# A change to a kernel

A Trainium2 kernel in raw Bass. Each change is traced through the code before it is run; then its result is given, and at the end why.

## The inputs

From the reference program:

~~~python
kernel_name = 'mk_xattn_ffn_d2_seqx_r4_8f4743'
~~~

The reference program's inputs, by name, type and shape:

~~~text
x: float32 [4, 1024, 256]
ctx_1024: float32 [4, 77, 256]
mask_BxSxS2_ik0: int32 [4, 1024, 77]
L0_xattn_Wq: float32 [256, 256]
L0_xattn_bq: float32 [256]
L0_xattn_Wk: float32 [256, 256]
L0_xattn_bk: float32 [256]
L0_xattn_Wv: float32 [256, 256]
L0_xattn_bv: float32 [256]
L0_xattn_Wo: float32 [256, 256]
L0_xattn_bo: float32 [256]
L0_ffn_W1: float32 [256, 1024]
L0_ffn_b1: float32 [1024]
L0_ffn_quantum_phases: float32 [1024]
L0_ffn_quantum_weights_real: float32 [1024]
L0_ffn_quantum_weights_imag: float32 [1024]
L0_ffn_W2: float32 [1024, 256]
L0_ffn_b2: float32 [256]
L1_xattn_W_kv: float32 [256, 512]
L1_xattn_b_kv: float32 [512]
L1_xattn_W_q: float32 [256, 256]
L1_xattn_b_q: float32 [256]
L1_xattn_W_o: float32 [256, 256]
L1_xattn_b_o: float32 [256]
L1_ffn_w_gate: float32 [704, 256]
L1_ffn_w_up: float32 [704, 256]
L1_ffn_w_down: float32 [256, 704]
~~~

## The kernel

This version passes the check below. Parts that the changes do not touch are left out, as marked.

~~~python
from contextlib import ExitStack
import concourse.bass as bass
from concourse import mybir
P = 128
ALU = mybir.AluOpType
ACT = mybir.ActivationFunctionType
AX = mybir.AxisListType
F32 = mybir.dt.float32
BF16 = mybir.dt.bfloat16
I32 = mybir.dt.int32
F32R = mybir.dt.float32r
B, S, D, KV = 4, 1024, 256, 77
H, HD = 16, 16
FF0, FF1 = 1024, 704
KC = D // P
R = S // P
T = B * R
HK = H * KV
NCH = -(-HK // P)
HKP = NCH * P
CH = [c * P // KV for c in range(NCH)]
NJ = 3
VW = HD + 1
QB = 16
V_SLOTS = [(c, h, max(CH[c], 8 * h), min(CH[c] + NJ, 8 * h + 8)) for c in range(NCH) for h in range(KC)
# ... lines 26 to 34 left out
ATT_FIRST, ATT_LAST, ATT_LOOP_FROM, ATT_LOOP_TO = -3, T + 2, 5, T - 3
# ... lines 36 to 42 left out
def valid(t, n=T):
    return not isinstance(t, int) or 0 <= t < n
def wait(eng, sem, count):
    if not isinstance(count, int) or count > 0:
        eng.wait_ge(sem, count)
# ... lines 48 to 52 left out
def build(nc, x_in, ctx_in, mask_in, att0_in, att1_in, w1_in, w2_in, w4_in, cols_in, rows_in,
          blockmask_in, headmask_in, ident_in, out):
    with ExitStack() as ctx:
        def sb(name, shape, dt=F32):
            return ctx.enter_context(nc.sbuf_tensor(name, shape, dt))
        def sem(name):
            return ctx.enter_context(nc.semaphore(name))
        x = sb("x", [P, T, D])
# ... lines 61 to 66 left out
        ctxT = sb("ctxT", [P, KC, B * KV])
        wat = [sb(f"wat{l}", [P, KC, 4 * D]) for l in range(2)]
        vblk = sb("vblk", [P, B, NCH * NJ * VW])
# ... lines 70 to 73 left out
        in_xa, in_x0, in_x, in_w1, in_mask, in_ffn, in_w4 = (
            sem(n) for n in ("in_xa", "in_x0", "in_x", "in_w1", "in_mask", "in_ffn", "in_w4"))
        w_high, w_split, w4_max, w4_scale, w4_inv, w4_scaled, w4_val, w4_exp, w4_pow, w4_sum, w4_round = (
            sem(n) for n in ("w_high", "w_split", "w4_max", "w4_scale", "w4_inv", "w4_scaled", "w4_val", "w4_exp",
# ... lines 78 to 81 left out
        with ExitStack() as early:
# ... lines 83 to 87 left out
            with ExitStack() as keys:
                own(keys, "kblk0", [P, 2, B, KC, 8 * KV], F32R)
                own(keys, "wo0", [P, 2, KC, D], F32R)
                attention(nc, sem, 0, g)
            ffn_sine(nc, sem, g)
        with ExitStack() as keys:
            own(keys, "kblk1", [P, 2, B, KC, 8 * KV], F32R)
            own(keys, "wo1", [P, 2, KC, D], F32R)
            attention(nc, sem, 1, g)
        own(ctx, "wgu", [P, 2, KC, 2 * FF1], F32R)
        own(ctx, "wdT", [P, NF1, D])
        ffn_fp4(nc, sem, g)
class Context:
    def __init__(self, nc, sem, g, l, ctx, psK, psVT, psV):
        self.nc, self.g, self.l, self.psK, self.psVT, self.psV = nc, g, l, psK, psVT, psV
        self.k_mm, self.k_high, self.k_low, self.vT_mm, self.vT_ready, self.v_mm, self.vblk_done = (
            sem(f"b{l}_{n}") for n in ("k_mm", "k_high", "k_low", "vT_mm", "vT_ready", "v_mm", "vblk_done"))
        self.bias_mm, self.bias_done, self.wo_high, self.first_keys, self.more_keys = (
            sem(f"b{l}_{n}") for n in ("bias_mm", "bias_done", "wo_high", "first_keys", "more_keys"))
        self.kTs = ctx.enter_context(nc.sbuf_tensor(f"b{l}_kTs", [P, 2, KC, B * KV], F32R))
        self.vT = ctx.enter_context(nc.sbuf_tensor(f"b{l}_vT", [P, KC, B, 3 * KV], F32))
    def key_products(self, pe):
        nc, l, ctxT, wat = self.nc, self.l, self.g["ctxT"], self.g["wat"][self.l]
        for h in range(KC):
            for k in range(KC):
                mm = nc.tensor.matmul(self.psK[h][:, 0:B * KV], wat[:, k, D + h * P:D + (h + 1) * P], ctxT[:, k, :],
                                      start=(k == 0), stop=(k == KC - 1))
            mm.then_inc(self.k_mm, 1)
    def value_products(self, pe):
        nc, l, ctxT, wat, cols = self.nc, self.l, self.g["ctxT"], self.g["wat"][self.l], self.g["cols"]
        for h in range(KC):
            for k in range(KC):
                mm = nc.tensor.matmul(self.psVT[h][:, 0:B * KV], wat[:, k, 3 * D + h * P:3 * D + (h + 1) * P],
                                      ctxT[:, k, :], start=(k == 0), stop=(k == KC - 1))
            mm.then_inc(self.vT_mm, 1)
        for k in range(KC):
            mm = nc.tensor.matmul(self.psV[1][:, 0:D],
                                  cols[:, C_BV + 2 * l + k:C_BV + 2 * l + k + 1].broadcast_to([P, P]),
                                  wat[:, k, 2 * D:3 * D], start=(k == 0), stop=(k == KC - 1))
        mm.then_inc(self.bias_mm, 1)
    def value_transposes(self, pe):
        pe.wait_ge(self.vT_ready, KC)
# ... lines 130 to 140 stand in the diff
        bk = C_BK + 2 * self.l
        for h in range(KC):
            act.wait_ge(self.k_mm, h + 1)
            self.nc.scalar.activation(self.kTs[:, 0, h, :], self.psK[h][:, 0:B * KV], ACT.Identity,
                                      bias=self.g["cols"][:, bk + h:bk + h + 1]).then_inc(self.k_high, 1)
    def value_copies(self, act):
        for h in range(KC):
            act.wait_ge(self.vT_mm, h + 1)
            self.nc.scalar.copy(self.vT[:, h].rearrange("p b (r k) -> p b r k", r=3),
                                self.psVT[h][:, 0:B * KV].rearrange("p (b k) -> p b k", b=B).unsqueeze(2)
                                .broadcast_to([P, B, 3, KV])).then_inc(self.vT_ready, 1)
    def projection_high(self, act):
        self.nc.scalar.copy(self.g[f"wo{self.l}"][:, 0], self.g["wat"][self.l][:, :, 2 * D:3 * D]).then_inc(self.wo_high, 1)
    def head_block(self, b, n):
        return (self.g[f"kblk{self.l}"][:, :, b, :, n * KV:(n + 1) * KV],
                self.kTs[:, :, :, b * KV:(b + 1) * KV].bitcast(F32), self.g["headmask"][:, n:n + 1])
    def first_keys_on_scalar(self, act):
        act.wait_ge(self.k_low, KC)
        for n in range(DVE_KEYS, 8):
            dst, src, mask = self.head_block(0, n)
            self.nc.scalar.activation(dst, src, ACT.Copy, scale=mask).then_inc(self.first_keys, 1)
    def first_keys_on_vector(self, dve):
        dve.wait_ge(self.k_low, KC)
        for n in range(DVE_KEYS):
            dst, src, mask = self.head_block(0, n)
            self.nc.vector.tensor_scalar(dst, src, mask, None, ALU.mult).then_inc(self.first_keys, 1)
    def later_keys(self, act, n):
        dst, src, mask = self.head_block(1 + n // 8, n % 8)
        self.nc.scalar.activation(dst, src, ACT.Copy, scale=mask).then_inc(self.more_keys, 1)
    def key_lows(self, dve):
        bk = C_BK + 2 * self.l
        for h in range(KC):
            dve.wait_ge(self.k_high, h + 1)
            self.nc.vector.scalar_tensor_tensor(self.kTs[:, 1, h, :], self.psK[h][:, 0:B * KV],
                                                self.g["cols"][:, bk + h:bk + h + 1],
                                                self.kTs[:, 0, h, :].bitcast(F32), ALU.add, ALU.subtract
                                                ).then_inc(self.k_low, 1)
    def bias_row(self, dve):
        l, rows = self.l, self.g["rows"]
        dve.wait_ge(self.bias_mm, 1)
        self.nc.vector.tensor_tensor(rows[:, 2 * l, :], rows[:, 2 * l, :], self.psV[1][:, 0:D],
                                     ALU.add).then_inc(self.bias_done, 1)
    def projection_low(self, dve):
        l, g = self.l, self.g
        dve.wait_ge(self.wo_high, 1)
        self.nc.vector.tensor_tensor(g[f"wo{l}"][:, 1], g["wat"][l][:, :, 2 * D:3 * D], g[f"wo{l}"][:, 0].bitcast(F32),
                                     ALU.subtract)
    def values(self, dve):
        nc, l, g = self.nc, self.l, self.g
        vb = g["vblk"][:].rearrange("p b (n w) -> p b n w", w=VW)
        if l == 0:
            nc.vector.tensor_copy(vb[:, :, :, HD:VW],
                                  g["blockmask"][:, :].unsqueeze(1).unsqueeze(3).broadcast_to([P, B, NCH * NJ, 1]))
        for n, (c, h, h0, h1) in enumerate(V_SLOTS):
            dve.wait_ge(self.v_mm, n + 1)
# ... lines 196 to 202 stand in the diff
class Inputs:
    def __init__(self, nc, sem, g, ctx):
        self.nc, self.g = nc, g
        self.in_cols, self.in_const, self.in_ctx, self.in_wk, self.in_w0, self.ang_link, self.ang_ready, self.sin_ready = (
            sem(n) for n in ("in_cols", "in_const", "in_ctx", "in_wk", "in_w0", "ang_link", "ang_ready", "sin_ready"))
        self.expo_set = sem("expo_set")
        self.ang = ctx.enter_context(nc.sbuf_tensor("ang", [P, 4, 16], F32))
        self.linked = 0
    def loads(self, sp):
        g, x, wat = self.g, self.g["x"], self.g["wat"]
        xv = g["x_in"].rearrange("b (p r) d -> b p r d", r=R)
        w0 = g["att0_in"].rearrange("(k p) n -> p k n", p=P)
        sp.dma_start(g["ctxT"][:], g["ctx_in"].rearrange("(k p) n -> p k n", p=P)).then_inc(self.in_ctx, 16)
        sp.dma_start(wat[0][:, :, D:2 * D], w0[:, :, D:2 * D]).then_inc(self.in_wk, 16)
        sp.dma_start(x[:, 0:2, :], xv[0][:, 0:2, :]).then_inc(g["in_xa"], 16)
        sp.dma_start(wat[0][:, :, 0:D], w0[:, :, 0:D]).then_inc(self.in_w0, 16)
        sp.dma_start(wat[0][:, :, 2 * D:4 * D], w0[:, :, 2 * D:4 * D]).then_inc(self.in_w0, 16)
        sp.dma_start(x[:, 2:R, :], xv[0][:, 2:R, :]).then_inc(g["in_x0"], 16)
        for b in range(1, B):
            sp.dma_start(x[:, b * R:(b + 1) * R, :], xv[b]).then_inc(g["in_x"], 16)
        for n, name in enumerate(("w1_in", "w2_in")):
            sp.dma_start(g["w4"][:, n * KC * FF0:(n + 1) * KC * FF0].rearrange("p (k n) -> p k n",
                                                                             n=g[name].shape[1]),
                         g[name].rearrange("(k p) n -> p k n", p=P)).then_inc(g["in_ffn"], 16)
        sp.dma_start(wat[1][:], g["att1_in"].rearrange("(k p) n -> p k n", p=P)).then_inc(g["in_w1"], 16)
    def constants(self, act):
        g = self.g
        act.dma_start(g["cols"][:], g["cols_in"]).then_inc(self.in_cols, 16)
        for dst, src in ((g["ident"], "ident_in"), (g["headmask"], "headmask_in"), (g["rows"], "rows_in"),
# ... lines 232 to 274 left out
def w_high_parts(nc, act, g, n):
    src, high, _ = w_quarter(g, n)
    act.wait_ge(g["in_ffn"], 32)
    nc.scalar.copy(high, src).then_inc(g["w_high"], 1)
def w_low_parts(nc, dve, g, n):
    src, high, low = w_quarter(g, n)
    dve.wait_ge(g["w_high"], n + 1)
    nc.vector.tensor_tensor(low, src, high.bitcast(F32), ALU.subtract).then_inc(g["w_split"], 1)
def w_quarter(g, n):
    width = KC * FF0 // 2
    dst, half = g[("w1", "w2")[n // 2]], n % 2
    parts = [dst[:, part].rearrange("p k n -> p (k n)")[:, half * width:(half + 1) * width] for part in range(2)]
    return g["w4"][:, n * width:(n + 1) * width], parts[0], parts[1]
# ... lines 288 to 327 left out
def attention(nc, sem, l, g):
    x, ident, identb, cols, rows, expo = (g[n] for n in ("x", "ident", "identb", "cols", "rows", "expo"))
    wat, kblk, vblk = g["wat"][l], g[f"kblk{l}"], g["vblk"]
    scale = float(HD) ** -0.5
    ROW = 2 * l
    with ExitStack() as ctx:
        def sb(name, shape, dt=F32):
            return ctx.enter_context(nc.sbuf_tensor(f"a{l}_{name}", shape, dt))
        def ps(name, shape, dt=F32):
            return ctx.enter_context(nc.psum_tensor(f"a{l}_{name}", shape, dt))
        def sm(name):
            return sem(f"a{l}_{name}")
        st = sb("st", [P, 2, 6])
        mv = sb("mv", [P, 2, 2])
        rstd = sb("rstd", [P, 2, 1])
        xhat = sb("xhat", [P, 2, D])
        xTs = sb("xTs", [P, 2, KC * P])
        qTs = sb("qTs", [P, 2, 2, KC, P], F32R)
        mx = sb("mx", [P, 2, H])
        shifted = sb("shifted", [P, 2, HKP])
        prob = sb("prob", [P, 2, HKP])
        rden = sb("rden", [P, 2, H])
        on = sb("on", [P, 2, D])
        oTs = sb("oTs", [P, 2, 2, KC * P], F32R)
        if l:
            mask = sb("mask", [P, T * KV], I32)
            mb = sb("mb", [P, T * KV], BF16)
            mb_set = sm("mb_set")
        psS = [ps(f"psS{n}", [P, 512]) for n in range(3)]
        psT = [ps(f"psT{n}", [P, 512]) for n in range(2)]
        psO = ps("psO", [P, 512])
        psQ = ps("psQ", [P, 512])
        psY = ps("psY", [P, 512])
        pad_set, st_set, mv_ready, ve_set, rstd_ready, xhat_ready, bias_added = (sm(n) for n in (
            "pad_set", "st_set", "mv_ready", "ve_set", "rstd_ready", "xhat_ready", "bias_added"))
        xT_mm, xT_copied, q_mm, q_high, score_mm, mx_set, shifted_ready, prob_mm, prob_ready = (sm(n) for n in (
            "xT_mm", "xT_copied", "q_mm", "q_high", "score_mm", "mx_set", "shifted_ready", "prob_mm", "prob_ready"))
        q_low, oT_low, wo = sm("q_low"), sm("oT_low"), g[f"wo{l}"]
        pv_mm, rden_set, on_ready, oT_mm, oT_high, y_mm, x_done = (sm(n) for n in (
            "pv_mm", "rden_set", "on_ready", "oT_mm", "oT_high", "y_mm", "x_done"))
        FIRST, LAST, LOOP_FROM, LOOP_TO = ATT_FIRST, ATT_LAST, ATT_LOOP_FROM, ATT_LOOP_TO
# ... lines 369 to 377 stand in the diff
            @block.vector
            def _(dve):
                def outputs(t, u):
                    wait(dve, pv_mm, t + 1)
                    o = psO[:, 0:H * VW].rearrange("p (h w) -> p h w", w=VW)
                    nc.vector.reciprocal(rden[:, u, :].unsqueeze(2), o[:, :, HD:VW]).then_inc(rden_set, 1)
                    wait(dve, rden_set, t + 1)
                    wait(dve, oT_mm, t - 1)
                    nc.vector.tensor_tensor(on[:, u, :].rearrange("p (h d) -> p h d", d=HD), o[:, :, 0:HD],
                                            rden[:, u, :].unsqueeze(2).broadcast_to([P, H, HD]),
                                            ALU.mult).then_inc(on_ready, 1)
                def row_max(t, u, n):
                    h0, h1 = SCORE_BANKS[n]
                    wait(dve, score_mm, 3 * t + n + 1)
                    nc.vector.tensor_reduce(mx[:, u, h0:h1],
                                            psS[n][:, 0:(h1 - h0) * KV].rearrange("p (h k) -> p h k", k=KV),
                                            AX.X, ALU.max).then_inc(mx_set, 1)
                def shift(t, u, n):
                    h0, h1 = SCORE_BANKS[n]
                    wait(dve, mx_set, 3 * t + n + 1)
                    if n == 0:
                        wait(dve, prob_mm, 3 * (t - 1))
                    nc.vector.tensor_tensor(
                        shifted[:, u, h0 * KV:h1 * KV].rearrange("p (h k) -> p h k", k=KV),
                        psS[n][:, 0:(h1 - h0) * KV].rearrange("p (h k) -> p h k", k=KV),
                        mx[:, u, h0:h1].unsqueeze(2).broadcast_to([P, h1 - h0, KV]),
                        ALU.subtract).then_inc(shifted_ready, 1)
                def residual(t):
                    wait(dve, y_mm, t + 1)
                    wait(dve, bias_added, t + 1)
                    nc.vector.tensor_tensor(x[:, t, :], x[:, t, :], psY[:, 0:D], ALU.add).then_inc(x_done, 1)
# ... lines 409 to 413 left out
                def step(i, u):
# ... lines 415 to 422 left out
                    if valid(i - 2):
                        wait(dve, oT_high, i - 1)
                        nc.vector.tensor_tensor(oTs[:, u, 1, :], psY[:, 0:KC * P], oTs[:, u, 0, :].bitcast(F32),
# ... lines 426 to 428 left out
                        shift(i, u, 2)
                    if piece_of(i) is not None:
                        if piece_of(i) == 0:
                            dve.wait_ge(g["in_w4"], 16)
                        w4_scales(nc, dve, g, piece_of(i), u, 0)
                    if l == 0 and i + 3 == 0:
                        dve.wait_ge(g["in_xa"], 16)
                    if l == 0 and i + 3 == 2:
                        dve.wait_ge(g["in_x0"], 16)
                    if l == 0 and i + 3 == R:
                        dve.wait_ge(g["in_x"], 16 * (B - 1))
                    if valid(i + 3):
                        nc.vector.bn_stats(st[:, v, :], x[:, i + 3, :]).then_inc(st_set, 1)
                        wait(dve, st_set, i + 4)
                    if piece_of(i) is not None:
                        w4_scales(nc, dve, g, piece_of(i), u, 1)
                    if valid(i + 1):
                        wait(dve, q_high, i + 2)
                        for k in range(KC):
                            last = nc.vector.scalar_tensor_tensor(
                                qTs[:, v, 1, k, :], psQ[:, k * P:(k + 1) * P],
                                cols[:, C_BQ + 2 * l + k:C_BQ + 2 * l + k + 1], qTs[:, v, 0, k, :].bitcast(F32),
                                ALU.add, ALU.subtract)
                        last.then_inc(q_low, 1)
                    if piece_of(i) is not None:
                        w4_scales(nc, dve, g, piece_of(i), u, 2)
                    if valid(i + 2):
                        normalise(i + 2, u)
                    if piece_of(i) is not None:
# ... lines 458 to 465 stand in the diff
                        w4_powers(nc, dve, g, piece_of(i), u)
                nc.vector.memset(shifted[:, 0, HK:HKP], 0.0).then_inc(pad_set, 1)
                nc.vector.memset(shifted[:, 1, HK:HKP], 0.0).then_inc(pad_set, 1)
                def masks(b):
                    part = slice(b * R * KV, (b + 1) * R * KV)
                    if b == 0:
                        dve.wait_ge(g["in_mask"], 16 * B)
                    nc.vector.tensor_scalar(mb[:, part], mask[:, part], 0.0, MASKED, ALU.is_equal, ALU.mult
                                            ).then_inc(mb_set, 1)
                if inputs:
                    inputs.angles(dve)
                step(-3, 1)
                context.key_lows(dve)
                step(-2, 0)
                if inputs:
                    dve.wait_ge(inputs.in_const, 16 * 4)
                context.first_keys_on_vector(dve)
                context.bias_row(dve)
# ... lines 484 to 495 stand in the diff
            if l == 0:
                @block.sync
                def _(sp):
                    inputs.loads(sp)
                    sp.wait_ge(g["w_split"], 4)
                    sp.dma_start(g["w4"][:], g["w4_in"]).then_inc(g["in_w4"], 16)
            if l:
                @block.sync
                def _(sp):
                    for b in range(B):
                        sp.dma_start(mask[:, b * R * KV:(b + 1) * R * KV],
                                     g["mask_in"][b].rearrange("(p r) k -> p (r k)", r=R)).then_inc(g["in_mask"], 16)
            @block.gpsimd
            def _(pool):
                def step(i, u):
                    t = i + 3
                    if piece_of(i) is not None:
                        w4_scale_up(nc, pool, g, piece_of(i), u)
                    if valid(t):
                        v = 1 - u
                        wait(pool, mv_ready, t + 1)
                        nc.gpsimd.tensor_tensor(rstd[:, v, :], mv[:, v, 1:2], expo[:, 1:2], ALU.add).then_inc(ve_set, 1)
                        wait(pool, ve_set, t + 1)
                        nc.gpsimd.tensor_tensor(rstd[:, v, :], rstd[:, v, :], expo[:, 0:1], ALU.pow
                                                ).then_inc(rstd_ready, 1)
                    if valid(t - 1):
                        wait(pool, xhat_ready, t)
                        if t == 1:
                            pool.wait_ge(context.bias_done, 1)
                        nc.gpsimd.tensor_tensor(x[:, t - 1, :], x[:, t - 1, :], rows[:, ROW, :], ALU.add
                                                ).then_inc(bias_added, 1)
                    if piece_of(i) is not None:
                        w4_rounding(nc, pool, g, piece_of(i), u)
                if inputs:
                    inputs.fill(pool)
                for i in range(FIRST, LAST):
                    step(i, i % 2)
            @block.scalar
            def _(act):
                def step(i, u):
                    v = 1 - u
                    if valid(i + 1):
                        t = i + 1
                        wait(act, xT_mm, t + 1)
                        wait(act, q_mm, t - 1)
                        nc.scalar.copy(xTs[:, v, :], psQ[:, 0:KC * P]).then_inc(xT_copied, 1)
                    if valid(i - 2):
                        t = i - 2
# ... lines 544 to 551 stand in the diff
                            wait(act, prob_mm, 3 * t + n + 1)
                            if n == 0:
                                wait(act, pv_mm, t - 1)
                            nc.scalar.activation(prob[:, v, c0 * P:c1 * P], psT[(3 * v + n) % 2][:, 0:(c1 - c0) * P],
                                                 ACT.Exp, scale=scale).then_inc(prob_ready, 1)
                        if n == 0 and valid(i + 1):
                            t = i + 1
                            wait(act, q_mm, t + 1)
                            wait(act, score_mm, 3 * (t - 1))
                            for k in range(KC):
                                last = nc.scalar.activation(qTs[:, v, 0, k, :], psQ[:, k * P:(k + 1) * P], ACT.Identity,
                                                            bias=cols[:, C_BQ + 2 * l + k:C_BQ + 2 * l + k + 1])
                            last.then_inc(q_high, 1)
                if inputs:
                    inputs.constants(act)
                    inputs.sines(act)
                    act.wait_ge(inputs.in_const, 16 * 4)
                if l:
                    act.wait_ge(g["in_w1"], 16)
                context.key_copies(act)
                context.first_keys_on_scalar(act)
# ... lines 573 to 581 stand in the diff
            @block.tensor
            def _(pe):
                def scores(t, u):
                    wait(pe, q_low, t + 1)
                    if t == 0:
                        pe.wait_ge(context.first_keys, 8)
                    elif t % R == 0:
                        pe.wait_ge(context.more_keys, 8 * (t // R))
                    if l and t % R == 0:
                        pe.wait_ge(mb_set, t // R + 1)
                    for n, (h0, h1) in enumerate(SCORE_BANKS):
                        wait(pe, shifted_ready, 3 * (t - 1) + n + 1)
                        if l:
                            nc.tensor.matmul(psS[n][:, 0:(h1 - h0) * KV].rearrange("p (h k) -> p h k", k=KV), identb[:],
                                             mb[:, t * KV:(t + 1) * KV].unsqueeze(1).broadcast_to([P, h1 - h0, KV]),
                                             start=True, stop=False, skip_group_check=True)
                        for k in range(KC):
                            a, b = max(h0, 8 * k), min(h1, 8 * k + 8)
                            if a < b:
                                for m, (p, r) in enumerate(((1, 0), (0, 1), (0, 0))):
                                    mm = nc.tensor.matmul(psS[n][:, (a - h0) * KV:(b - h0) * KV], qTs[:, u, p, k, :],
                                                          kblk[:, r, t // R, k, (a - 8 * k) * KV:(b - 8 * k) * KV],
                                                          start=(l == 0 and m == 0), stop=(m == 2),
                                                          skip_group_check=True)
                        mm.then_inc(score_mm, 1)
                def transpose_pair(dst, src, done):
                    for k in range(KC):
                        mm = nc.tensor.transpose(dst[:, k * P:(k + 1) * P], src[:, k * P:(k + 1) * P], ident[:])
                    mm.then_inc(done, 1)
                def queries(t, u):
                    if valid(t):
                        wait(pe, xT_copied, t + 1)
                        for h in range(KC):
                            for k in range(KC):
                                mm = nc.tensor.matmul(psQ[:, h * P:(h + 1) * P], wat[:, k, h * P:(h + 1) * P],
# ... lines 617 to 622 stand in the diff
                        scores(i, u)
                    if valid(i + 1):
                        t = i + 1
# ... lines 626 to 636 stand in the diff
                            if n == 0:
                                wait(pe, pad_set, 2)
                                wait(pe, shifted_ready, 3 * t + 3)
                            wait(pe, prob_ready, 3 * t + n - 1)
                            for c in range(c0, c1):
                                mm = nc.tensor.transpose(psT[(3 * v + n) % 2][:, (c - c0) * P:(c - c0 + 1) * P],
                                                         shifted[:, v, c * P:(c + 1) * P], ident[:])
                            mm.then_inc(prob_mm, 1)
                            if n == 0:
# ... lines 646 to 651 stand in the diff
                        terms = [(k, a, b) for k in range(KC) for a, b in ((1, 0), (0, 1), (0, 0))]
                        for m, (k, a, b) in enumerate(terms):
                            mm = nc.tensor.matmul(psY[:, 0:D], oTs[:, u, a, k * P:(k + 1) * P], wo[:, b, k, :],
                                                  start=(m == 0), stop=(m == len(terms) - 1))
                        mm.then_inc(y_mm, 1)
                    if valid(i - 1):
                        t = i - 1
                        wait(pe, on_ready, t)
                        if t == 0:
                            pe.wait_ge(context.vblk_done, len(V_SLOTS))
                        for c in range(NCH):
                            for n, (c0, _) in enumerate(EXP_GROUPS):
                                if c == c0:
                                    wait(pe, prob_ready, 3 * t + n + 1)
                            n = min(NJ, H - CH[c])
                            mm = nc.tensor.matmul(psO[:, CH[c] * VW:(CH[c] + n) * VW], prob[:, v, c * P:(c + 1) * P],
                                                  vblk[:, t // R, c * NJ * VW:(c * NJ + n) * VW],
                                                  start=(c == 0), stop=(c == NCH - 1), skip_group_check=True)
                        mm.then_inc(pv_mm, 1)
                if inputs:
                    pe.wait_ge(inputs.in_ctx, 16)
                    pe.wait_ge(inputs.in_wk, 16)
                else:
                    pe.wait_ge(g["in_w1"], 16)
                context.key_products(pe)
                if inputs:
                    pe.wait_ge(inputs.in_cols, 16)
                    pe.wait_ge(inputs.in_const, 16 * 4)
                    pe.wait_ge(inputs.in_w0, 32)
# ... lines 681 to 689 stand in the diff
    G = 4
    NG = T // G
    NF = FF0 // P
    N = G * P
    AHEAD = 3
    with ExitStack() as ctx:
        def sb(name, shape, dt=F32):
            return ctx.enter_context(nc.sbuf_tensor(f"s_{name}", shape, dt))
        def ps(name, shape, dt=F32):
            return ctx.enter_context(nc.psum_tensor(f"s_{name}", shape, dt))
        def sm(name):
            return sem(f"s_{name}")
        st = sb("st", [P, G, 6])
        mv = sb("mv", [P, G, 2])
        rstd = sb("rstd", [P, G, 1])
        xTs = sb("xTs", [P, 2, 2, KC, N], F32R)
        pre = sb("pre", [P, 2, N])
        hid = sb("hid", [P, 4, 2, N], F32R)
        arg = sb("arg", [P, 4, N])
        turn = sb("turn", [P, 2, N])
        sine = sb("sine", [P, 2, N])
        old_w = g["wat"][0][:].rearrange("p k n -> p (k n)")
        xhat = old_w[:, 0:G * D].rearrange("p (q n) -> p q n", q=G)
        full = old_w[:, G * D:G * D + 2 * N].rearrange("p (u n) -> p u n", u=2)
        psH = [ps(f"psH{n}", [P, N]) for n in range(4)]
        psY = [ps(f"psY{n}", [P, 2, D]) for n in range(2)]
        psX = [ps(f"psX{n}", [P, G, P]) for n in range(KC)]
        st_set, mv_ready, ve_set, rstd_ready, xhat_ready, bias_added, xT_mm, xT_high, xT_low = (sm(n) for n in (
            "st_set", "mv_ready", "ve_set", "rstd_ready", "xhat_ready", "bias_added", "xT_mm", "xT_high", "xT_low"))
        h_mm, arg_ready, turn_set, red_ready, sine_ready, pre_ready, hid_full, hid_low, hid_used, x_done = (
            sm(n) for n in ("h_mm", "arg_ready", "turn_set", "red_ready", "sine_ready", "pre_ready", "hid_full",
                            "hid_low", "hid_used", "x_done"))
# ... lines 722 to 724 left out
        with nc.Block() as block:
            @block.vector
            def _(dve):
                def residual(s):
                    wait(dve, hid_used, NF * (s + 1))
                    wait(dve, bias_added, G * (s + 1))
                    for b in range(2):
                        xs = x[:, bass.ds(s * G + 2 * b, 2), :]
                        nc.vector.tensor_tensor(xs, xs, psY[b][:], ALU.add).then_inc(x_done, 1)
# ... lines 734 to 801 left out
            def _(act):
                def step(s, u):
                    for f in range(NF):
# ... lines 805 to 820 left out
                        if f == 2 and valid(s + 1, NG):
                            wait(act, xT_mm, s + 2)
                            for k in range(KC):
                                nc.scalar.copy(xTs[:, 1 - u, 0, k, :], psX[k][:].rearrange("p q n -> p (q n)")
# ... lines 825 to 834 left out
            def _(pe):
                PARTS = ((1, 0), (0, 1), (0, 0))
                def step(s, u):
                    for f in range(NF):
                        s2, f2 = at(s, f + AHEAD)
                        if valid(s2, NG):
# ... lines 841 to 845 left out
                            for m, (k, a, b) in enumerate(terms):
                                mm = nc.tensor.matmul(psH[f2 % 4][:], w1[:, a, k, f2 * P:(f2 + 1) * P],
                                                      xTs[:, u if f + AHEAD < NF else 1 - u, b, k, :],
                                                      start=(m == 0), stop=(m == len(terms) - 1))
                            mm.then_inc(h_mm, 1)
                        s0, f0 = at(s, f - 1)
                        if valid(s0, NG):
                            wait(pe, hid_low, NF * s0 + f0 + 1)
                            for q in range(G):
                                if f0 == 0 and q % 2 == 0:
                                    wait(pe, x_done, 2 * (s0 - 1) + q // 2 + 1)
                                for a, b in PARTS:
                                    mm = nc.tensor.matmul(psY[q // 2][:, q % 2, :],
# ... lines 859 to 862 left out
                            mm.then_inc(hid_used, 1)
                        if f == 1 and valid(s + 1, NG):
                            wait(pe, xhat_ready, G * (s + 2))
                            for k in range(KC):
                                for q in range(G):
                                    mm = nc.tensor.transpose(psX[k][:, q, :], xhat[:, q, k * P:(k + 1) * P], ident[:])
                            mm.then_inc(xT_mm, 1)
                run_steps(step, FIRST, LAST, LOOP_FROM)
def ffn_fp4(nc, sem, g):
# ... lines 872 to 875 left out
    NG = T // SG
    KICK = 1.5 * 2.0 ** 22
    SEGMENTS = ((0, 512), (512, 1024), (1024, 2 * FF1))
    HTA = 4
    with ExitStack() as ctx:
        def sb(name, shape, dt=F32):
            return ctx.enter_context(nc.sbuf_tensor(f"f_{name}", shape, dt))
        def ps(name, shape, dt=F32):
            return ctx.enter_context(nc.psum_tensor(f"f_{name}", shape, dt))
        def sm(name):
            return sem(f"f_{name}")
# ... lines 887 to 889 left out
        mv = sb("mv", [P, T, 2])
        rstd = sb("rstd", [P, T, 1])
        shift = sb("shift", [P, T, 1])
# ... lines 893 to 911 left out
        psY = ps("psY", [P, 512])
# ... lines 913 to 921 left out
        hT_mm, hT_copied, y_mm, x_done, stored = (sm(n) for n in ("hT_mm", "hT_copied", "y_mm", "x_done", "stored"))
        w_mm, w_copied, w_low = (sm(n) for n in ("w_mm", "w_copied", "w_low"))
        FIRST, LAST = -10, T + 3
# ... lines 925 to 942 left out
        with nc.Block() as block:
            @block.vector
            def _(dve):
# ... lines 946 to 950 left out
                def residual(t):
                    wait(dve, y_mm, t + 1)
                    nc.vector.tensor_tensor(x[:, t, :], x[:, t, :], psY[:, 0:D], ALU.subtract).then_inc(x_done, 1)
# ... lines 954 to 1055 left out
            def _(pool):
# ... lines 1057 to 1091 left out
                def step(i):
                    if valid(i):
                        h_up(i, i % 2)
                    wait(pool, hexp_set, min(i + 1, T))
                    wait(pool, xpow_ready, min(i + 4, T))
# ... lines 1097 to 1109 left out
            def _(act):
# ... lines 1111 to 1122 left out
                def x_high(t, u):
                    wait(act, xT_mm, t + 1)
                    wait(act, gu_mm, 2 * t - 2)
                    nc.scalar.copy(xTs[:, u, 0, :], psX).then_inc(xT_high, 1)
# ... lines 1127 to 1137 left out
                def hT_copies(t, u):
                    wait(act, hT_mm, 2 * t + 1)
                    wait(act, y_mm, t - 1)
                    nc.scalar.copy(hTs[:, u, 0:HTA * P], psA[:]).then_inc(hT_copied, 1)
                def hT_rest(t, u):
                    wait(act, hT_mm, 2 * t + 2)
                    nc.scalar.copy(hTs[:, u, HTA * P:], psB[:, 0:256]).then_inc(hT_copied, 1)
                def weight_copy(n):
                    wait(act, w_mm, n + 1)
                    nc.scalar.copy(groups[n][1][0], banks[n % 5][:, 0:groups[n][2]]).then_inc(w_copied, 1)
# ... lines 1148 to 1172 left out
            def _(pe):
                TERMS = [(k, a, b) for k in range(KC) for a, b in ((1, 0), (0, 1), (0, 0))]
                def products(u, segment):
                    n0, n1 = SEGMENTS[segment]
                    for n, (k, a, b) in enumerate(TERMS):
                        mm = nc.tensor.matmul(psGU[:, n0:n1], xTs[:, u, a, k * P:(k + 1) * P], wgu[:, b, k, n0:n1],
                                              start=(n == 0), stop=(n == len(TERMS) - 1))
                    return mm
                def step(i):
# ... lines 1182 to 1186 left out
                    if valid(i - 3):
                        t = i - 3
                        wait(pe, x_done, t)
                        wait(pe, hT_copied, 2 * t + 1)
                        for c in range(NF1):
                            if c == HTA:
                                wait(pe, hT_copied, 2 * t + 2)
                            mm = nc.tensor.matmul(psY[:, 0:D], hTs[:, 1 - u, c * P:(c + 1) * P], wdT[:, c, :],
                                                  start=(c == 0), stop=(c == NF1 - 1))
                        mm.then_inc(y_mm, 1)
                    if valid(i + 1):
# ... lines 1198 to 1200 left out
                        for k in range(KC):
                            mm = nc.tensor.transpose(psX[:, k * P:(k + 1) * P], xres[:, 1 - u, k * P:(k + 1) * P],
                                                     ident[:])
                        mm.then_inc(xT_mm, 1)
# ... lines 1205 to 1208 left out
                    if valid(i - 2):
# ... lines 1210 to 1214 left out
                        for c in range(HTA):
                            mm = nc.tensor.transpose(psA[:, c * P:(c + 1) * P], hres[:, u, c * P:(c + 1) * P], ident[:])
                        mm.then_inc(hT_mm, 1)
                        wait(pe, hT_copied, 2 * t)
                        wait(pe, xT_low, min(i + 2, T))
                        for c in range(HTA, NF1):
                            mm = nc.tensor.transpose(psB[:, (c - HTA) * P:(c - HTA + 1) * P],
                                                     hres[:, u, c * P:(c + 1) * P], ident[:])
                        mm.then_inc(hT_mm, 1)
                for n, (parts, _, _) in enumerate(groups):
                    wait(pe, w_copied, n - 4)
                    wait(pe, w_low, min(n - 4, LOWS))
                    for q, src in enumerate(parts):
                        mm = nc.tensor.transpose(banks[n % 5][:, q * P:(q + 1) * P], src, ident[:])
                    mm.then_inc(w_mm, 1)
# ... lines 1230 to 1234 left out
            def _(sp):
                for t in range(0, T, OUT_TILES):
                    b, r = t // R, t % R
                    sp.wait_ge(x_done, t + OUT_TILES)
                    sp.dma_start(out[b].rearrange("(p r) d -> p r d", r=R)[:, r:r + OUT_TILES, :],
                                 x[:, t:t + OUT_TILES, :]).then_inc(stored, 16)
                sp.wait_ge(stored, 16 * (T // OUT_TILES))
def kernel(x, ctx_1024, mask_BxSxS2_ik0, L0_xattn_Wq, L0_xattn_bq, L0_xattn_Wk, L0_xattn_bk, L0_xattn_Wv, L0_xattn_bv,
# ... lines 1243 to 1249 left out
    def chunked(v):
        return np.asarray(v).reshape(-1, P).T
    def by_rows(w, width):
        w = np.asarray(w)
        w = np.concatenate([w, np.zeros((-w.shape[0] % P, w.shape[1]), f32)], axis=0)
        w = np.concatenate([w, np.zeros((w.shape[0], width - w.shape[1]), f32)], axis=1)
        return w.reshape(-1, P, width).transpose(1, 0, 2).reshape(P, -1)
    w_kv = np.asarray(L1_xattn_W_kv).reshape(D, H, 2, HD)
    b_kv = np.asarray(L1_xattn_b_kv).reshape(H, 2, HD)
    row = np.arange(NCH * P).reshape(NCH, P).T[:, :, None]
    head = np.asarray(CH)[None, :, None] + np.arange(NJ)[None, None, :]
    arrays = {
        "x": np.asarray(x),
        "ctx": np.asarray(ctx_1024).transpose(2, 0, 1).reshape(D, B * KV),
        "mask": np.asarray(mask_BxSxS2_ik0),
        "att0": np.concatenate([np.asarray(w).T for w in (L0_xattn_Wq, L0_xattn_Wk, L0_xattn_Wo, L0_xattn_Wv)],
# ... lines 1266 to 1279 left out
        "headmask": (np.arange(P)[:, None] // HD == np.arange(8)[None]).astype(f32),
# ... lines 1281 to 1288 left out
    args.append(nc.dram_tensor("out_x", (B, S, D), F32, kind="ExternalOutput").ap())
# ... lines 1290 to 1292 left out
~~~

## The check

Each version is built for the chip and then run in the instruction-level simulator with its race detector on. The run must end, and the outputs must be finite and agree with the reference within bounds. A version can fail by a data race, a semaphore race, a deadlock, NaN or inf, wrong values, a read of memory that it has not written, or a refusal by the build. The simulator fills memory that was never written with NaN and refuses most reads of bytes that still belong to an earlier tile.

## Change 1, to the kernel above

~~~diff
--- before.py
+++ after.py
@@ -130,11 +130,11 @@
         for n, (c, h, _, _) in enumerate(V_SLOTS):
             if n == 1:
                 pe.wait_ge(self.bias_done, 1)
-            if n >= 2:
-                pe.wait_ge(self.vblk_done, n - 1)
+            if n >= 4:
+                pe.wait_ge(self.vblk_done, n - 3)
             off = (c * P) % KV
             for b in range(B):
-                mm = self.nc.tensor.transpose(self.psV[n % 2][:, b * P:(b + 1) * P], self.vT[:, h, b, off:off + P],
+                mm = self.nc.tensor.transpose(self.psV[n % 4][:, b * P:(b + 1) * P], self.vT[:, h, b, off:off + P],
                                               self.g["ident"][:])
             mm.then_inc(self.v_mm, 1)
     def key_copies(self, act):
@@ -196,7 +196,7 @@
             i0, width, col = c * NJ + h0 - CH[c], h1 - h0, (h0 - 8 * h) * HD
             nc.vector.tensor_tensor(
                 vb[:, :, i0:i0 + width, 0:HD],
-                self.psV[n % 2][:].rearrange("p (b n) -> p b n", b=B)[:, :, col:col + width * HD]
+                self.psV[n % 4][:].rearrange("p (b n) -> p b n", b=B)[:, :, col:col + width * HD]
                 .rearrange("p b (n w) -> p b n w", w=HD),
                 g["blockmask"][:, i0:i0 + width].unsqueeze(1).unsqueeze(3).broadcast_to([P, B, width, HD]),
                 ALU.mult).then_inc(self.vblk_done, 1)
@@ -369,9 +369,9 @@
         assert LOOP_FROM + 2 < R
         def piece_of(i):
             return i - LOOP_FROM if l == 0 and LOOP_FROM <= i < LOOP_TO else None
-        def quarter_of(i):
-            return i if l == 0 and 0 <= i < 4 else None
-        context = Context(nc, sem, g, l, ctx, psS[0:2], psT, (psO, psY))
+        def quarters_of(i):
+            return {1: (0,), 2: (1,), 3: (2, 3)}.get(i, ()) if l == 0 else ()
+        context = Context(nc, sem, g, l, ctx, psS[0:2], psT, (psO, psY, *psT))
         inputs = Inputs(nc, sem, g, ctx) if l == 0 else None
         KEY_STEPS = 12
         with nc.Block() as block:
@@ -458,8 +458,8 @@
                         w4_scales(nc, dve, g, piece_of(i), u, 3)
                     if valid(i + 3):
                         nc.vector.bn_aggr(mv[:, v, :], st[:, v, :]).then_inc(mv_ready, 1)
-                    if quarter_of(i) is not None:
-                        w_low_parts(nc, dve, g, quarter_of(i))
+                    for n in quarters_of(i):
+                        w_low_parts(nc, dve, g, n)
                     if valid(i - 2):
                         residual(i - 2)
                     if piece_of(i) is not None:
@@ -484,12 +484,13 @@
                 if l:
                     masks(0)
                 step(-1, 1)
-                context.values(dve)
                 for i in range(0, LAST):
                     step(i, i % 2)
                     if i == 0:
+                        context.values(dve)
+                    if i == 1:
                         context.projection_low(dve)
-                    if i == 0 and inputs:
+                    if i == 4 and inputs:
                         inputs.coefficients(dve)
                     if l and 0 < i < B:
                         masks(i)
@@ -544,8 +545,8 @@
                         wait(act, oT_mm, t + 1)
                         wait(act, y_mm, t - 1)
                         nc.scalar.copy(oTs[:, u, 0, :], psY[:, 0:KC * P]).then_inc(oT_high, 1)
-                    if quarter_of(i) is not None:
-                        w_high_parts(nc, act, g, quarter_of(i))
+                    for n in quarters_of(i):
+                        w_high_parts(nc, act, g, n)
                     for n, (c0, c1) in enumerate(EXP_GROUPS):
                         t = i - 1
                         if valid(t):
@@ -573,9 +574,10 @@
                 for i in range(FIRST, 0):
                     step(i, i % 2)
                 context.value_copies(act)
-                context.projection_high(act)
                 for i in range(0, LAST):
                     step(i, i % 2)
+                    if i == 0:
+                        context.projection_high(act)
                     if i < KEY_STEPS:
                         context.later_keys(act, 2 * i)
                         context.later_keys(act, 2 * i + 1)
@@ -617,6 +619,10 @@
                                                       xTs[:, u, k * P:(k + 1) * P],
                                                       start=(k == 0), stop=(k == KC - 1))
                         mm.then_inc(q_mm, 1)
+                def attended(t, u):
+                    wait(pe, on_ready, t + 1)
+                    wait(pe, x_done, t)
+                    transpose_pair(psY, on[:, u, :], oT_mm)
                 def step(i, u):
                     v = 1 - u
                     if valid(i):
@@ -626,11 +632,8 @@
                         wait(pe, xhat_ready, t + 1)
                         wait(pe, q_low, t)
                         transpose_pair(psQ, xhat[:, v, :], xT_mm)
-                    if valid(i - 2):
-                        t = i - 2
-                        wait(pe, on_ready, t + 1)
-                        wait(pe, x_done, t)
-                        transpose_pair(psY, on[:, u, :], oT_mm)
+                    if valid(i - 2) and i != T:
+                        attended(i - 2, u)
                     if valid(i - 1):
                         t = i - 1
                         for n, (c0, c1) in enumerate(EXP_GROUPS):
@@ -646,6 +649,8 @@
                                 queries(i + 1, v)
                     else:
                         queries(i + 1, v)
+                    if i == T:
+                        attended(i - 2, u)
                     if valid(i - 2):
                         t = i - 2
                         wait(pe, oT_low, t + 1)
@@ -681,9 +686,10 @@
                 context.value_products(pe)
                 for i in range(FIRST, 0):
                     step(i, i % 2)
-                context.value_transposes(pe)
                 for i in range(0, LAST):
                     step(i, i % 2)
+                    if i == 0:
+                        context.value_transposes(pe)
 def ffn_sine(nc, sem, g):
     x, ident, cols, rows, expo = (g[n] for n in ("x", "ident", "cols", "rows", "expo"))
     w1, w2, coef, thb = g["w1"], g["w2"], g["coef"], g["thb"]
~~~

### Trace

1. The diff in order.
   - `value_transposes` and `values`: slot n uses `psV[n % 4]`, and the wait becomes `vblk_done >= n - 3` from n = 4.
   - `quarters_of`: weight quarters 0, 1, (2, 3) run at i = 1, 2, 3.
   - `Context`: psV becomes (psO, psY, psT[0], psT[1]); psT also remains psVT.
   - Vector: `values` runs after step 0, `projection_low` after step 1, `coefficients` after step 4.
   - Scalar: `projection_high` runs after step 0.
   - Tensor: `attended` is split out. At i = T it runs after the probability-transpose loop. `value_transposes` runs after step 0.

2. Slots. HK = 16*77 = 1232, NCH = 10, T = 32. CH = 0, 1, 3, 4, 6, 8, 9, 11, 13, 14. Only c = 4 spans both halves (heads 6, 7 and head 8). Counting non-empty ranges gives 11 slots, n = 0..10; the filter at the end of `V_SLOTS` is in a left-out line. Banks by n%4: 0 psO, 1 psY, 2 psT0, 3 psT1, 4 psO, 5 psY, 6 psT0, 7 psT1, 8 psO, 9 psY, 10 psT0.

3. Are the first uses of the new banks ordered? `value_products` fills psT as psVT. Scalar reads it in `value_copies`, which increments vT_ready twice. `pe.wait_ge(self.vT_ready, KC)` precedes slot 0, so slots 2 and 3 cannot overwrite unread products. psY holds the bias product until `bias_row`; `if n == 1: pe.wait_ge(self.bias_done, 1)` covers slot 1.

4. Reuse inside the loop. At n = 4 the wait is vblk_done >= 1, so slot 0 has been read. At n = 6 it is 3, so slot 2 has been read. At n = 10 it is 7, so slots 0 to 6 have been read. Each wait names the previous user of its bank. When the loop ends, Vector may still owe the reads of slots 7 (psT1), 8 (psO), 9 (psY) and 10 (psT0).

5. Which tensor instructions next write those banks? After `value_transposes` comes step(1, 1), with v = 0.
   - `scores(1, 1)` waits q_low >= 2 and shifted_ready >= 1, 2, 3.
   - The xhat transpose for t = 2 waits xhat_ready >= 3 and q_low >= 2.
   - `valid(-1)` is false, so `attended` is skipped.
   - For t = 0, n = 0 the target is `psT[(3 * v + n) % 2]` = psT0. The waits are pad_set >= 2, shifted_ready >= 3 and prob_ready >= -1, which the `wait` helper drops.

6. Does any of these waits imply that `values` has finished? Vector runs step(0, 0) whole, then `context.values(dve)`, then step 1. In step 0, `shift(i, u, 2)` is the third shift for t = 0, so shifted_ready reaches 3. The q_low increment for `valid(i + 1)` reaches 2, and `normalise(i + 2)` covers t = 2. pad_set is incremented before step -3. All are available before `values` issues its first multiply.

7. Could slot 10's own semaphores close it? Tensor increments v_mm to 11 after filling psT0, and Vector waits `v_mm >= n + 1` before reading it. That orders write before read. The return edge would be vblk_done >= 11, printed as `pe.wait_ge(context.vblk_done, len(V_SLOTS))`, but that stands before the `psO` products in the `valid(i - 1)` block, after the psT writes. So the n = 0 transposes of step 1 overwrite psT0 with nothing ordering them after Vector's slot 10 read.

8. The n = 1 group writes psT1, whose last reader is slot 7, needing vblk_done >= 8. Its prob_ready threshold is 0, so no wait is issued. Between the groups `queries(2, v)` waits xT_copied, which Scalar provides from xT_mm; that does not involve `values` either. This is a second unordered pair. The scores of step 1 may give Vector time, but elapsed time is not an ordering. The Trainium skill's PSUM page says two engines on one bank and quadrant at once raise a collision with no stall, and should be semaphore-guarded.

9. psO and psY after the loop: the psO products wait vblk_done >= 11, and psY is next written by `attended(0)` at i = 2, later on the same queue. These two banks are covered.

10. Weight quarters. Scalar raises w_high to 1, 2, then 4 in steps 1, 2, 3; Vector waits n + 1 in the same steps. w_split reaches 4 in step 3, and pieces start at i = 5 behind in_w4. No cycle appears.

11. Projection. Scalar writes wo high after step 0, and Vector waits wo_high after step 1. The first psY product is at i = 2 behind oT_low, which Vector issues in step 2 after `projection_low`. The moved `coefficients` body is left out, so nothing is concluded about it.

12. Does deferring `attended` at i = T = 32 close a cycle? Scalar step 32 has `valid(30)`, and before the exponentials it waits `wait(act, oT_mm, t + 1)`, that is 31. oT_mm = 31 now comes from `attended(30, u)`, after the group loop.

13. In that loop t = 31. There are three groups, as the stride in `3 * t + n + 1` shows and as ten chunks in four-chunk banks require. At n = 2 Tensor waits prob_ready >= 3*31 + 1 = 94. Steps through 31 give 93; the 94th increment is the first exponential of Scalar step 32, behind the oT_mm wait. Tensor and Scalar therefore wait on each other, a hang near the end of layer 0's attention.

14. Two faults stand. The unordered psT0 and psT1 writes at step 1 exist whatever the timing, as no semaphore path leads from the last `values` reads to them. They are met about thirty steps before the hang at i = 32. With the race detector on, the forecast is a data race on the psT banks; the hang would come next if the race went unreported.

Verdict before the run: it fails with a data race (chance of passing: 3 in 100).

### Result

The version failed with a data race.

~~~text
PsumBankConflict: PSUM bank conflict (core 0): DVE READ(a0_psT0) and the earlier PE WRITE(a0_psT0) both use PSUM bank 3, partitions 0-31, and nothing orders them: the earlier instruction is PE instruction #96 and engine DVE is only synchronized with PE instructions through #78.
Prior Instruction I-2569 :  PE Matmult out=[dt.float32@a0_psT0_set+384:[[512, 128], [1, 128]]] in=[dt.float32@ident_set:[[128, 128], [1, 128]], dt.float32@a0_shifted_set+384:[[2560, 128], [1, 128]]] start_tensor_calc=True stop_tensor_calc=True is_transpose=True tile_size=(128, 128) tile_position=(0, 0)  update:S[a0_prob_mm]++1
Current Instruction I-150 : DVE TensorTensor wait:S[b0_v_mm]>=11 out=[dt.float32@vblk_set+459:[[2040, 128], [510, 4], [17, 2], [1, 16]]] in=[dt.float32@a0_psT0_set+96:[[512, 128], [128, 4], [1, 32]], dt.float32@blockmask_set+27:[[30, 128], [0, 4], [1, 2], [0, 16]]] op=AluOpType.mult  update:S[b0_vblk_done]++1
~~~

## Trying a fix

Step 7 found it: psT0 at b0_v_mm >= 11 is slot 10, against a0_prob_mm's transposes. Step 8 covers psT1. One vblk_done >= 11 wait before t = 0's first group closes both. Steps 12 and 13 found the i = T cycle; attended must precede group n = 2's prob_ready wait.

~~~diff
--- before.py
+++ after.py
@@ -641,4 +641,8 @@
                                 wait(pe, pad_set, 2)
                                 wait(pe, shifted_ready, 3 * t + 3)
+                                if t == 0:
+                                    pe.wait_ge(context.vblk_done, len(V_SLOTS))
+                            if n == 2 and i == T:
+                                attended(i - 2, u)
                             wait(pe, prob_ready, 3 * t + n - 1)
                             for c in range(c0, c1):
@@ -650,6 +654,4 @@
                     else:
                         queries(i + 1, v)
-                    if i == T:
-                        attended(i - 2, u)
                     if valid(i - 2):
                         t = i - 2
~~~

Vector reaches values after step 0 and needs only Tensor's earlier work, so the new wait ends and orders every slot read before psT is rewritten. At i = 32, groups 0 and 1 need prob_ready 92 and 93, both available; attended then frees Scalar, which supplies 94. The new wait adds no cycle. The main remaining risk is the moved coefficients body, which is left out. Chance of passing: 86 in 100.

The patched version passed the check.

The run confirms that the check passes with both edits; neither was run alone, and the patched version was not run on a chip. The `vblk_done` wait cures the race and asks no more than slot 10's read needs. The same wait placed at the end of `value_transposes` would also hold back `scores(1, 1)`. The second edit gives up part of the deferral: at i = T group n = 2 again follows `attended`. The later `vblk_done` wait at t = 0 is now redundant.

## Why change 1 failed

A PSUM bank that another engine reads may be rewritten, in the same quadrant, only after a semaphore path from its last reader to the next writer; a wait that stands after the write gives none. The rule comes from the check and the code. In the starting kernel `values` used only psO and psY, so the `vblk_done` wait before the psO products sufficed.

The second fault has its own rule: an engine must not hold back, behind a wait, an increment which the other engine needs before it can end that wait. Before the change `attended` stood ahead of every group's transposes.

A chip can show the first fault too: the Trainium skill's PSUM page says two engines on one bank and quadrant at once raise an error and mostly give wrong reads, and a transpose that lands before Vector's read overwrites slot 10's values.

The trace in hindsight. The forecast was right. Steps 5 to 7 decided it and hold. Step 6 rests partly on left-out lines (`normalise`), and step 13 infers three groups because `EXP_GROUPS` is not printed. The psT1 pair of step 8 was not reported by itself.

No run reached the hang of steps 12 and 13: the failing run stopped at the race, and the patched version had both edits. The cycle follows from the printed waits, and the pass shows only that it is absent once `attended` stands before group n = 2.

To carry over. When a PSUM bank is lent to a second use and that use is moved later, find the bank's next writer on the Tensor queue and check that its waits, or those earlier on that queue, cover the last reader's completion, directly or through a chain of other semaphores; a wait placed after that write does not protect it. When a producer is deferred past a wait, check that the wait's own supplier does not need that producer first.
